# A change to a kernel

A Trainium2 kernel in raw Bass. Each change is traced through the code before it is run; then its result is given, and at the end why.

## The inputs

From the reference program:

~~~python
kernel_name = 'mk_flamingo_gated_d2_seqx_r4_fb84e5'
~~~

The reference program's inputs, by name, type and shape:

~~~text
x: float32 [16, 100, 512]
ctx_512: float32 [16, 361, 128]
g_xattn: float32 [2]
g_ffn: float32 [2]
L0_xattn_Wq: float32 [2048, 512]
L0_xattn_w_kc_q: float32 [16, 128, 384]
L0_xattn_w_kc_kv: float32 [16, 128, 128]
L0_xattn_W_qr: float32 [16, 384, 64]
L0_xattn_W_kr: float32 [16, 128, 64]
L0_xattn_Wo: float32 [512, 2048]
L0_ffn_w_gate: float32 [2048, 512]
L0_ffn_w_up: float32 [2048, 512]
L0_ffn_w_down: float32 [512, 2048]
L1_xattn_Wq: float32 [512, 512]
L1_xattn_Wkv_expand: float32 [1024, 128]
L1_xattn_Wout: float32 [512, 512]
L1_ffn_Wr: float32 [512, 7]
L1_ffn_br: float32 [7]
L1_ffn_gate_bias: float32 [7]
L1_ffn_Wup: float32 [7, 512, 512]
L1_ffn_bup: float32 [7, 512]
L1_ffn_Wgate: float32 [7, 512, 512]
L1_ffn_bgate: float32 [7, 512]
L1_ffn_Wdown: float32 [7, 512, 512]
L1_ffn_bdown: float32 [7, 512]
L1_ffn_Wsu: float32 [512, 512]
L1_ffn_bsu: float32 [512]
L1_ffn_Wsg: float32 [512, 512]
L1_ffn_bsg: float32 [512]
L1_ffn_Wsd: float32 [512, 512]
L1_ffn_bsd: float32 [512]
~~~

## The kernel

This version passes the check below. Parts that the changes do not touch are left out, as marked.

~~~python
from contextlib import ExitStack
import concourse.bass as bass
from concourse import mybir
from concourse.alu_op_type import AluOpType as ALU
F32 = mybir.dt.float32
F32R = mybir.dt.float32r
BF16 = mybir.dt.bfloat16
ACT = mybir.ActivationFunctionType
AX = mybir.AxisListType
B, S, D = 16, 100, 512
L, DC = 361, 128
LE = L + L % 2
KC = D // 128
EPS = 1e-5
H0, DK, CQ, R = 16, 128, 384, 64
PAIRS = H0 // 2
CB = CQ // 128
LC, LCN = 121, 3
HB = B // 2
# ... lines 20 to 36 left out
        self.rstd = self.sbuf("rstd", [S, B])
        self.nmr = self.sbuf("minus_mean_rstd", [S, B])
        self.stats = self.sbuf("bn_stats", [S, B, 6])
        self.std = self.sbuf("std", [S, B])
        self.ps = ctx.enter_context(nc.psum_tensor("banks", [128, 8, 512], F32))
# ... lines 42 to 56 left out
        self.rstd = core.sem(tag + "_rstd")
# ... lines 58 to 84 left out
def latent_attention(core, half, x_in, ctx_in, g_x, g_f, w_pack, rope_q, rope_k, first):
    nc, ps = core.nc, core.ps
# ... lines 87 to 89 left out
    with ExitStack() as own:
# ... lines 91 to 114 left out
        raw = flat[0:LC, 0:HB * LCN * DC].rearrange("p (b c d) -> p b c d", b=HB, c=LCN)
        trigk = wts[1][0:LC, 0:2 * LCN * DC].rearrange("p (t c d) -> p t c d", t=2, c=LCN)
        turned = wts[1][0:LC, 2 * LCN * DC:4 * LCN * DC].rearrange("p (i c d) -> p i c d", i=2, c=LCN)
        xn = [wts[1][0:S, 4 * LCN * DC + i * D:4 * LCN * DC + (i + 1) * D] for i in range(2)]
        ns = NormSems(core, tag)
# ... lines 120 to 122 left out
        turn, kv_roped = sem("turn"), sem("kv_roped")
        kv_t, kv_high, kv_low = sem("kv_transposed"), sem("kv_high"), sem("kv_low")
        normed, x_t, x_high, x_low = sem("normed"), sem("x_transposed"), sem("x_high"), sem("x_low")
# ... lines 126 to 130 left out
        with nc.Block() as block:
# ... lines 132 to 166 left out
            def _(pool):
# ... lines 168 to 179 left out
                pool.wait_ge(tabs, 32 if not first else 64)
                pool.wait_ge(kv_loaded, 16 * LCN)
                half_d = DC // 2
                for i in range(HB):
                    t = turned[:, i % 2]
                    pool.tensor_tensor(kv[:, i], raw[:, i], trigk[:, 0], ALU.mult).then_inc(turn, 1)
                    pool.tensor_tensor(t[:, :, 0:half_d], raw[:, i, :, half_d:DC],
                                       trigk[:, 1, :, 0:half_d], ALU.mult).then_inc(turn, 1)
                    pool.tensor_tensor(t[:, :, half_d:DC], raw[:, i, :, 0:half_d],
                                       trigk[:, 1, :, half_d:DC], ALU.mult).then_inc(turn, 1)
                    pool.wait_ge(turn, 3 * (i + 1))
                    pool.tensor_tensor(kv[:, i], kv[:, i], t, ALU.add).then_inc(kv_roped, 1)
            def low_parts(dve, i):
                dve.wait_ge(x_high, i + 1)
                dve.tensor_tensor(xtl[:, :, i * S:(i + 1) * S],
                                  ps[:, i % 2, 0:KC * S].rearrange("p (k s) -> p k s", k=KC),
                                  xth[:, :, i * S:(i + 1) * S].bitcast(F32), ALU.subtract).then_inc(x_low, 1)
                dve.wait_ge(kv_high, i + 1)
                dve.tensor_tensor(kvl[:, i, 0:L], ps[:, 2 + i % 2, 0:L], kvh[:, i, 0:L].bitcast(F32),
                                  ALU.subtract).then_inc(kv_low, 1)
            @block.vector
            def _(dve):
                if first:
                    dve.wait_ge(x_loaded, 16)
                norm_stats_dve(dve, core, ns, tiles)
                for i, t in enumerate(tiles):
                    if i >= 2:
                        dve.wait_ge(x_t, i - 1)
                    dve.tensor_scalar(xn[i % 2], core.x[:, t, :], core.rstd[:, t:t + 1],
                                      core.nmr[:, t:t + 1], ALU.mult, ALU.add).then_inc(normed, 1)
                    if i >= 1:
                        low_parts(dve, i - 1)
                for k, (w, high, low) in enumerate(parts0):
                    dve.wait_ge(w_high, k + 1)
                    dve.tensor_tensor(low, w, high.bitcast(F32), ALU.subtract).then_inc(w_split, 1)
                low_parts(dve, HB - 1)
            @block.tensor
            def _(pe):
                if first:
                    pe.wait_ge(ident_zero, 2)
                for i in range(HB):
# ... lines 221 to 223 left out
                    for k in range(KC):
                        mm = pe.transpose(ps[:, i % 2, k * S:(k + 1) * S], xn[i % 2][:, k * 128:(k + 1) * 128],
                                          core.ident[0:S, 0:S])
                    mm.then_inc(x_t, 1)
# ... lines 228 to 265 left out
        with nc.Block() as block:
            @block.sync
            def _(sp):
                sp.dma_start(wts[1][:], w_pack[1]).then_inc(w_in[1], 16)
                with sp.Fori(1, PAIRS // 2) as i:
                    for par in range(2):
                        n = i * 2 + par
                        sp.wait_ge(k_psum, (n - 1) * UNITS)
                        sp.dma_start(wts[par][:], w_pack[n]).then_inc(w_in[par], 16)
            @block.gpsimd
            def _(pool):
                def split(n, i, par):
# ... lines 278 to 280 left out
                    pool.tensor_tensor(wqh[:].rearrange("p k c -> p (k c)"), w["q"],
                                       core.zero[:, 0:1].to_broadcast([128, KC * 256]), ALU.add).then_inc(w_high, 1)
                    pool.wait_ge(w_high, n * 2 + 1)
                    pool.tensor_tensor(wql[:].rearrange("p k c -> p (k c)"), w["q"],
                                       wqh[:].rearrange("p k c -> p (k c)").bitcast(F32),
                                       ALU.subtract).then_inc(w_split, 1)
                    pool.wait_ge(b_psum, n * UNITS * CB)
                    pool.tensor_tensor(wch[:], w["kc"], core.zero[:, 0:1].to_broadcast([128, 2 * CQ]),
                                       ALU.add).then_inc(w_high, 1)
                    pool.wait_ge(w_high, n * 2 + 2)
                    pool.tensor_tensor(wcl[:], w["kc"], wch[:].bitcast(F32),
                                       ALU.subtract).then_inc(w_split, 1)
# ... lines 293 to 297 left out
            def _(pe):
                def project(n, u, blocks=range(KC)):
                    run, h = u // 2, u % 2
                    if u >= 2 and 0 in blocks:
                        pe.wait_ge(a_low, n * UNITS + u - 1)
                    for k in blocks:
                        xs = slice(run * NT, (run + 1) * NT)
                        wc = slice(h * 128, (h + 1) * 128)
# ... lines 306 to 308 left out
                    if KC - 1 in blocks:
                        mm.then_inc(a_psum, 1)
                def widen(n, u, c):
                    h, k = u % 2, u * CB + c
                    if c == 0:
                        pe.wait_ge(a_low, n * UNITS + u + 1)
                    if k >= 2:
                        pe.wait_ge(b_done, (n * UNITS * CB + k - 1) * 2)
                    wc = slice(h * CQ + c * 128, h * CQ + (c + 1) * 128)
                    for j, (a, b) in enumerate(((wch, qh), (wch, ql), (wcl, qh))):
                        mm = pe.matmul(ps[:, B_BANKS[k % 2], 0:NT], a[:, wc], b[:, u % 2, :],
                                       start=(j == 0), stop=(j == 2))
                    mm.then_inc(b_psum, 1)
                def narrow(n, run, w, part, parts):
                    steps = [(v, c) for c in range(CB) for v in range(2)]
                    each = len(steps) // parts
                    if part == 0:
                        pe.wait_ge(b_done, (n * UNITS + 2 * run + 2) * CB * 2)
                    for j in range(part * each, (part + 1) * each):
                        v, c = steps[j]
                        for h in range(2):
                            mm = pe.matmul(ps[h * R:(h + 1) * R, C_BANKS[run], 0:NT], w["r"][:, v, c, h, :],
                                           roped[:, h, v, c, :], start=(j == 0), stop=(j == 2 * CB - 1),
                                           skip_group_check=True)
                        if j == 2 * CB - 1:
                            mm.then_inc(c_psum, 1)
                        elif run == 0 and v == 1:
                            mm.then_inc(c_block, 1)
# ... lines 337 to 344 left out
                def scores(n, j):
# ... lines 346 to 349 left out
                    qs = slice(b * S, (b + 1) * S)
# ... lines 351 to 388 left out
                def pair(n, i, par, last=False):
# ... lines 390 to 393 left out
                    widen(n, 0, 0)
                    widen(n, 0, 1)
                    project(n, 2, lo)
                    widen(n, 0, 2)
                    project(n, 2, hi)
                    widen(n, 1, 0)
                    widen(n, 1, 1)
                    project(n, 3, lo)
                    widen(n, 1, 2)
                    project(n, 3, hi)
                    widen(n, 2, 0)
                    widen(n, 2, 1)
                    narrow(n, 0, w, 0, 1)
                    widen(n, 2, 2)
                    wout(w, 0)
                    absorb(n, 0, w)
                    widen(n, 3, 0)
                    wout(w, 1)
                    for s in range(SLOTS):
                        if s < ITEMS:
                            scores(n, s)
                        if s in WIDEN_LAST:
                            widen(n, 3, 1 + WIDEN_LAST.index(s))
# ... lines 417 to 422 left out
                        if s in NARROW:
                            narrow(n, 1, w, NARROW.index(s), len(NARROW))
                        if 2 <= s < ITEMS + 2:
                            turn_probs(n, s - 2)
                        if s in AHEAD and not last:
# ... lines 428 to 434 left out
                pair(PAIRS - 1, PAIRS // 2 - 1, 1, last=True)
            @block.scalar
            def _(act):
# ... lines 438 to 450 left out
                def wout_high(n, h):
                    act.wait_ge(m_psum, n * 2 + h + 1)
                    act.activation(mh[:, h, :], ps[:, 4 + h, :], ACT.Copy,
                                   scale=core.gates[:, 0:1]).then_inc(m_high, 1)
                def pair(n, last=False, early=True):
# ... lines 456 to 462 left out
                    for s in range(SLOTS):
                        if s < ITEMS:
# ... lines 465 to 467 left out
                            act.activation(prob[:, s % 4, 0:L], ps[0:S, s % 2, 0:L], ACT.Exp,
                                           bias=nmax[:, s % 4:s % 4 + 1],
                                           accum_out=sums[:, s % 4:s % 4 + 1]).then_inc(s_exp, 1)
# ... lines 471 to 492 left out
                        if s in AHEAD and not last:
# ... lines 494 to 500 left out
                pair(PAIRS - 1, last=True, early=False)
            @block.vector
            def _(dve):
                def low(n, u):
                    dve.wait_ge(a_high, n * UNITS + u + 1)
                    dve.tensor_tensor(ql[:, u % 2, :], ps[:, u % 2, 0:NT], qh[:, u % 2, :].bitcast(F32),
                                      ALU.subtract).then_inc(a_low, 1)
                def rope(n, u, c):
# ... lines 509 to 515 left out
                    for v in range(2):
                        dve.tensor_tensor(
# ... lines 518 to 520 left out
                            ALU.mult).then_inc(b_done, 1)
                def qk_low(n, run, h):
                    dve.wait_ge(k_high, n * UNITS + 2 * run + h + 1)
                    rs = slice(run * NT, (run + 1) * NT)
                    dve.tensor_tensor(kl[:, h, rs], ps[:, K_BANKS[run][h], 0:NT],
                                      kh[:, h, rs].bitcast(F32), ALU.subtract).then_inc(k_low, 1)
                def wout_low(n, h):
                    dve.wait_ge(m_high, n * 2 + h + 1)
                    dve.scalar_tensor_tensor(out=ml[:, h, :], in0=ps[:, 4 + h, :],
                                             scalar=core.gates[:, 0:1], in1=mh[:, h, :].bitcast(F32),
                                             op0=ALU.mult, op1=ALU.subtract).then_inc(m_low, 1)
                def pair(n, last=False):
# ... lines 533 to 545 left out
                    for s in range(SLOTS):
                        if s < ITEMS:
                            dve.wait_ge(s_psum, n * ITEMS + s + 1)
                            dve.tensor_reduce(nmax[:, s % 4:s % 4 + 1], ps[0:S, s % 2, 0:L], AX.X, ALU.max,
                                              negate=True).then_inc(s_max, 1)
                        if 1 <= s < ITEMS + 1:
                            j = s - 1
                            dve.wait_ge(s_exp, n * ITEMS + j + 1)
                            dve.reciprocal(rsum[:, j % 4:j % 4 + 1], sums[:, j % 4:j % 4 + 1]).then_inc(s_rec, 1)
                            dve.wait_ge(s_rec, n * ITEMS + j + 1)
                            dve.tensor_scalar(prob[:, j % 4, 0:L], prob[:, j % 4, 0:L],
                                              rsum[:, j % 4:j % 4 + 1], None, ALU.mult).then_inc(s_norm, 1)
                        if s in WIDEN_LAST:
                            rope(n, 3, 1 + WIDEN_LAST.index(s))
                        if s in (MIX - 2, MIX - 1):
                            wout_low(n, s - MIX + 2)
                        if s in (ABSORB + 1, ABSORB + 2):
                            qk_low(n, 1, s - ABSORB - 1)
                        if s in range(MIX, MIX + ITEMS, 2):
                            b = (s - MIX) // 2
                            dve.wait_ge(v_high, n * HB + b + 1)
                            dve.tensor_tensor(cl[:, b % 2, :, :].rearrange("p h s -> p (h s)"),
                                              ps[:, V_BANK, 0:2 * S],
                                              ch[:, b % 2, :, :].rearrange("p h s -> p (h s)").bitcast(F32),
                                              ALU.subtract).then_inc(v_low, 1)
                        if s in range(OUT, OUT + ITEMS, 2):
                            b = (s - OUT) // 2
                            dve.wait_ge(o_psum, n * HB + b + 1)
                            x = core.x[:, b0 + b, :]
                            dve.tensor_tensor(x, x, ps[0:S, O_BANK, :], ALU.add).then_inc(o_add, 1)
                        if s in AHEAD and not last:
                            low(n + 1, AHEAD.index(s))
                low(0, 0)
                low(0, 1)
                with dve.Fori(0, PAIRS // 2 - 1) as i:
                    for par in range(2):
                        pair(i * 2 + par)
                pair(PAIRS - 2)
                pair(PAIRS - 1, last=True)
DI = 2048
IC = DI // 128
NC = DI // 512
ROUND = 12582912.0
W_COUNT = float(DI * D)
def quantised_ffn(core, w_ffn):
    nc, ps = core.nc, core.ps
    tag = "qf_"
    GATE, UP, DOWN = range(3)
    with ExitStack() as own:
        def sb(name, shape, dt=F32):
            return core.sbuf(tag + name, shape, dt, own)
        def sem(name):
            return core.sem(tag + name)
        raw = sb("raw_weights", [128, 2, KC * DI])
        wq = sb("sign_weights", [128, 3, KC * DI], BF16)
        xqt = sb("x_quant_t", [128, KC, B * S], BF16)
        wsum, wscale, winv = sb("w_abs_sums", [128, 3]), sb("w_scale", [128, 3]), sb("w_inverse", [128, 3])
        ones = sb("ones", [128, 128])
        identb = sb("identity_bf16", [128, 128], BF16)
        rnd = sb("rounder", [128, 1])
        xmax, xscale, xinv = sb("x_max", [S, B]), sb("x_scale", [S, B]), sb("x_inverse", [S, B])
        gscale, uscale = sb("gate_scale", [S, B]), sb("up_scale", [S, B])
        hmax, hscale, hinv = sb("h_max", [S, 2]), sb("h_scale", [S, 2]), sb("h_inverse", [S, 2])
        oscale = sb("out_scale", [S, 2])
        dscale = sb("down_scale", [128, 1])
# ... lines 611 to 618 stand in the diff
        w_abs, w_tot, w_inv, w_small = sem("w_abs"), sem("w_total"), sem("w_inv"), sem("w_small")
        w_up, w_clip, w_done = sem("w_scaled"), sem("w_clipped"), sem("w_done")
        n_done, n_max, n_small, n_mul, n_q = sem("normed"), sem("x_absmax"), sem("x_small"), sem("x_scaled"), sem("x_quant")
        x_t, x_done = sem("x_transposed"), sem("x_t_out")
        scales = sem("scales")
        def psb(t):
            return ps[:, t % 2, :].bitcast(BF16)[:, 0:KC * S].rearrange("p (k s) -> p k s", k=KC)
# ... lines 626 to 656 stand in the diff
                small = [0]
                def chain(ins):
                    small[0] += 1
                    ins.then_inc(w_small, 1)
                    dve.wait_ge(w_small, small[0])
                def inverse(m):
                    dve.wait_ge(w_tot, m + 1)
                    chain(dve.tensor_scalar(wscale[:, m:m + 1], ps[:, 5 + m, 0:1], 1.0 / W_COUNT, EPS,
# ... lines 665 to 709 stand in the diff
                                  ALU.mult).then_inc(scales, 1)
# ... lines 711 to 730 stand in the diff
        t_psum, t_out = sem("h_t_psum"), sem("h_t_out")
        o_psum, o_add = sem("out_psum"), sem("out_added")
        def pst(half):
            return ps[:, 4 + half, :].bitcast(BF16)[:, 0:IC // 2 * S].rearrange("p (k s) -> p k s", k=IC // 2)
# ... lines 735 to 742 stand in the diff
                            for k in range(KC):
                                mm = pe.matmul(ps[0:S, bank + c % 2, :], xqt[:, k, bass.ds(t * S, S)],
# ... lines 745 to 751 stand in the diff
                            pe.wait_ge(t_out, t * 2 + half - 1)
                        for k in range(IC // 2):
                            i = half * (IC // 2) + k
# ... lines 755 to 772 stand in the diff
                def own_scale(t, par):
                    act.copy(gs[:, par:par + 1], gscale[:, bass.ds(t, 1)]).then_inc(gs_ready, 1)
                def widen(t, par, c):
                    act.wait_ge(gs_ready, t + 1)
                    act.wait_ge(g_psum, t * NC + c + 1)
                    act.activation(h[:, par, c * 512:(c + 1) * 512], ps[0:S, c % 2, :], ACT.Silu,
                                   scale=gs[:, par:par + 1]).then_inc(g_out, 1)
                def turn(t, par):
# ... lines 781 to 801 stand in the diff
                    for c in range(NC):
                        cs = slice(c * 512, (c + 1) * 512)
                        dve.wait_ge(u_psum, t * NC + c + 1)
                        dve.wait_ge(g_out, t * NC + c + 1)
                        dve.scalar_tensor_tensor(out=h[:, par, cs], in0=ps[0:S, 2 + c % 2, :],
                                                 scalar=uscale[:, bass.ds(t, 1)], in1=h[:, par, cs],
                                                 op0=ALU.mult, op1=ALU.mult).then_inc(u_out, 1)
                def quantise(t, par):
                    k = slice(par, par + 1)
                    dve.wait_ge(u_out, t * NC + NC)
                    dve.tensor_reduce(hmax[:, k], h[:, par, :], AX.X, ALU.max,
                                      apply_absolute_value=True).then_inc(h_max, 1)
                    dve.wait_ge(h_max, t + 1)
                    dve.tensor_scalar(hscale[:, k], hmax[:, k], 1.0 / 127.0, EPS,
                                      ALU.mult, ALU.add).then_inc(h_small, 1)
                    dve.wait_ge(h_small, t * 3 + 1)
                    dve.reciprocal(hinv[:, k], hscale[:, k]).then_inc(h_small, 1)
                    dve.tensor_scalar(oscale[:, k], hscale[:, k], dscale[0:S, 0:1], None,
                                      ALU.mult).then_inc(h_small, 1)
                    dve.wait_ge(h_small, t * 3 + 3)
                    dve.tensor_scalar(h[:, par, :], h[:, par, :], hinv[:, k], ROUND,
                                      ALU.mult, ALU.add).then_inc(h_mul, 1)
                    dve.wait_ge(h_mul, t + 1)
                    dve.tensor_scalar(hq[:, par, :], h[:, par, :], ROUND, 127.0,
                                      ALU.subtract, ALU.min).then_inc(h_q, 1)
                def add(t, par):
                    dve.wait_ge(o_psum, t + 1)
                    x = core.x[:, bass.ds(t, 1), :].rearrange("p t d -> p (t d)")
                    dve.scalar_tensor_tensor(out=x, in0=ps[0:S, 6 + par, :], scalar=oscale[:, par:par + 1],
                                             in1=x, op0=ALU.mult, op1=ALU.add).then_inc(o_add, 1)
                widen(0, 0)
                quantise(0, 0)
                widen(1, 1)
                quantise(1, 1)
                with dve.Fori(0, B // 2 - 1) as i:
                    for par in range(2):
                        t = i * 2 + par
                        widen(t + 2, par)
                        add(t, par)
                        quantise(t + 2, par)
                add(B - 2, 0)
                add(B - 1, 1)
H1 = 16
HD = D // H1
HPB = 128 // HD
A_Q, A_O, A_K, A_V = 0, KC * D, 2 * KC * D, 2 * KC * D + D
A_ALL = A_V + D
FAR = -3.0e38
def causal_attention(core, ctx_in, w_att):
    nc, ps = core.nc, core.ps
    tag = "ca_"
    with ExitStack() as own:
# ... lines 854 to 858 left out
        wqh, wql = sb("wq_high", [128, KC, D], F32R), sb("wq_low", [128, KC, D], F32R)
        woh, wol = sb("wo_high", [128, KC, D], F32R), sb("wo_low", [128, KC, D], F32R)
        lat = sb("latents", [S, B, DC])
        xn = sb("xn", [S, 2, D])
# ... lines 863 to 867 left out
        v = sb("values", [S, 2, D])
# ... lines 869 to 873 left out
        ns = NormSems(core, tag)
        w_in, l_in, mask_zero, consts = sem("weights_in"), sem("latents_in"), sem("mask_zero"), sem("consts")
        w_high, w_low = sem("weights_high"), sem("weights_low")
        normed, x_t, x_high, x_low = sem("normed"), sem("x_transposed"), sem("x_high"), sem("x_low")
# ... lines 878 to 888 left out
        with nc.Block() as block:
            @block.sync
            def _(sp):
                sp.dma_start(w[:], w_att).then_inc(w_in, 16)
                sp.dma_start(lat[:], ctx_in[:, 0:S, :].rearrange("b p d -> p b d")).then_inc(l_in, 16)
# ... lines 894 to 901 left out
            def _(act):
                norm_stats_act(act, core, ns, range(B))
            @block.vector
            def _(dve):
                norm_stats_dve(dve, core, ns, range(B))
                dve.wait_ge(w_in, 16)
                for k, (high, low, at) in enumerate(((wqh, wql, A_Q), (woh, wol, A_O))):
                    hv, lv = (a[:].rearrange("p k d -> p (k d)") for a in (high, low))
                    dve.tensor_copy(hv, w[:, at:at + KC * D]).then_inc(w_high, 1)
                    dve.wait_ge(w_high, k + 1)
                    dve.tensor_tensor(lv, w[:, at:at + KC * D], hv.bitcast(F32), ALU.subtract).then_inc(w_low, 1)
                dve.wait_ge(l_in, 16)
        with nc.Block() as block:
            @block.tensor
            def _(pe):
# ... lines 917 to 928 left out
                def turn(g, j):
                    pe.wait_ge(s_norm, g * ITEMS + j + 1)
                    if j >= 2:
                        pe.wait_ge(t_out, g * ITEMS + j - 1)
                    for h in range(HPB):
                        mm = pe.transpose(ps[0:S, 2 + j % 2, h * S:(h + 1) * S], p[:, j % 4, h, :],
                                          core.ident[0:S, 0:S])
                    mm.then_inc(t_psum, 1)
# ... lines 937 to 955 left out
                with pe.Fori(0, B // GB) as g:
                    for t in range(GB):
# ... lines 958 to 960 left out
                        for k in range(KC):
                            mm = pe.transpose(ps[:, t % 2, k * S:(k + 1) * S], xn[:, t % 2, k * 128:(k + 1) * 128],
                                              core.ident[0:S, 0:S])
                        mm.then_inc(x_t, 1)
# ... lines 965 to 985 left out
                    for s in range(SLOTS):
# ... lines 987 to 990 left out
                        if 3 <= s < ITEMS + 3:
                            turn(g, s - 3)
# ... lines 993 to 997 left out
            def _(act):
                with act.Fori(0, B // GB) as g:
                    for t in range(GB):
                        act.wait_ge(x_t, g * GB + t + 1)
# ... lines 1002 to 1005 left out
                    for c in range(KC):
                        act.wait_ge(q_psum, g * KC + c + 1)
                        act.activation(qt[:, c].rearrange("p b s -> p (b s)"), ps[:, 4 + c % 2, 0:NT], ACT.Copy,
                                       scale=float(HD) ** -0.5).then_inc(q_out, 1)
                    for c in range(KC):
                        act.wait_ge(k_psum, g * KC + c + 1)
                        for h in range(HPB):
                            hp = slice(h * HD, (h + 1) * HD)
                            act.copy(kt[hp, :, c, h, :],
                                     ps[hp, c % 2, 0:NT].rearrange("p (b s) -> p b s", b=GB)).then_inc(k_out, 1)
                    for s in range(SLOTS):
# ... lines 1017 to 1028 left out
                        if s >= PV_AT and (s - PV_AT) % KC == 0:
# ... lines 1030 to 1033 left out
                            act.activation(oh[:, b % 2].rearrange("p c s -> p (c s)"), ps[:, 5, 0:KC * S],
                                           ACT.Copy, scale=core.gates[:, 1:2]).then_inc(m_high, 1)
            @block.gpsimd
            def _(pool):
                with pool.Fori(0, B // GB) as g:
                    for s in range(ITEMS + 2):
                        if s >= 2:
                            k = (s - 2) % 4
                            pool.wait_ge(s_rec, g * ITEMS + s - 1)
                            pool.tensor_tensor(p[:, k], p[:, k], rs[:, k].unsqueeze(2).to_broadcast([S, HPB, S]),
                                               ALU.mult).then_inc(s_norm, 1)
                        if s < ITEMS:
                            k = s % 4
                            pool.wait_ge(s_max, g * ITEMS + s + 1)
                            pool.tensor_tensor(p[:, k], p[:, k], mx[:, k].unsqueeze(2).to_broadcast([S, HPB, S]),
                                               ALU.subtract).then_inc(s_sub, 1)
            @block.vector
            def _(dve):
                with dve.Fori(0, B // GB) as g:
                    for t in range(GB):
                        if t >= 2:
                            dve.wait_ge(x_t, g * GB + t - 1)
                        at = g * GB + t
                        dve.tensor_scalar(xn[:, t % 2, :], core.x[:, bass.ds(at, 1), :].rearrange("p t d -> p (t d)"),
                                          core.rstd[:, bass.ds(at, 1)], core.nmr[:, bass.ds(at, 1)],
                                          ALU.mult, ALU.add).then_inc(normed, 1)
                        if t == 0:
                            dve.tensor_copy(lats[:], lat[:, bass.ds(g * GB, GB), :]).then_inc(l_now, 1)
                        if t >= 1:
                            dve.wait_ge(x_high, g * GB + t)
                            dve.tensor_tensor(xtl[:, :, (t - 1) * S:t * S],
                                              ps[:, (t - 1) % 2, 0:KC * S].rearrange("p (k s) -> p k s", k=KC),
                                              xth[:, :, (t - 1) * S:t * S].bitcast(F32), ALU.subtract).then_inc(x_low, 1)
                    dve.wait_ge(x_high, g * GB + GB)
                    dve.tensor_tensor(xtl[:, :, (GB - 1) * S:],
                                      ps[:, (GB - 1) % 2, 0:KC * S].rearrange("p (k s) -> p k s", k=KC),
                                      xth[:, :, (GB - 1) * S:].bitcast(F32), ALU.subtract).then_inc(x_low, 1)
                    for s in range(SLOTS):
                        if 2 <= s < ITEMS + 2:
# ... lines 1073 to 1075 left out
                            dve.tensor_reduce(sm[:, k], p[:, k], AX.X, ALU.add).then_inc(s_sum, 1)
                            dve.wait_ge(s_sum, g * ITEMS + j + 1)
                            dve.reciprocal(rs[:, k], sm[:, k]).then_inc(s_rec, 1)
                        if s < ITEMS:
                            k = s % 4
                            dve.wait_ge(s_psum, g * ITEMS + s + 1)
                            dve.tensor_tensor(p[:, k], ps[0:S, s % 2, 0:NT].rearrange("p (h s) -> p h s", h=HPB),
                                              mask[:].unsqueeze(1).to_broadcast([S, HPB, S]),
                                              ALU.add).then_inc(s_mask, 1)
                            dve.wait_ge(s_mask, g * ITEMS + s + 1)
                            dve.tensor_reduce(mx[:, k], p[:, k], AX.X, ALU.max).then_inc(s_max, 1)
# ... lines 1087 to 1090 left out
                        if s >= PV_AT and (s - PV_AT) % KC == 0:
                            b = (s - PV_AT) // KC
                            dve.wait_ge(m_high, g * GB + b + 1)
                            dve.scalar_tensor_tensor(out=ol[:, b % 2].rearrange("p c s -> p (c s)"),
                                                     in0=ps[:, 5, 0:KC * S], scalar=core.gates[:, 1:2],
                                                     in1=oh[:, b % 2].rearrange("p c s -> p (c s)").bitcast(F32),
                                                     op0=ALU.mult, op1=ALU.subtract).then_inc(m_low, 1)
                        if s >= OUT_AT and (s - OUT_AT) % KC == 0:
# ... lines 1099 to 1101 left out
                            dve.tensor_tensor(x, x, ps[0:S, 6 + b % 2, :], ALU.add).then_inc(o_add, 1)
E = 7
EA = E + 1
MATS = 3
UP, GATE, DOWN = range(MATS)
def expert_ffn(core, w_exp, b_exp, b_down, w_router, b_router, order):
    nc, ps = core.nc, core.ps
    tag = "ex_"
    with ExitStack() as own:
# ... lines 1111 to 1115 left out
        raw = sb("raw_weights", [128, MATS, KC * D])
        wh, wl = sb("weights_high", [128, MATS, KC * D], F32R), sb("weights_low", [128, MATS, KC * D], F32R)
        bias, bias_now = sb("biases", [128, EA, 2, KC]), sb("biases_now", [128, 2, KC])
# ... lines 1119 to 1124 left out
        xn = [flat[0:S, i * D:(i + 1) * D] for i in range(2)]
        sgf, gmf = sg[:].rearrange("p k n -> p (k n)"), gm[:].rearrange("p k n -> p (k n)")
        bd = gmf[0:EA, 0:D]
# ... lines 1128 to 1133 left out
        one, two, hit = sb("first", [S, B, E]), sb("second", [S, B, E]), sb("hit", [S, B, E])
        top = sb("top", [S, B])
        ns = NormSems(core, tag)
# ... lines 1137 to 1139 left out
        normed, x_t, x_high, x_low = sem("normed"), sem("x_transposed"), sem("x_high"), sem("x_low")
# ... lines 1141 to 1147 left out
        def load(sp, e, m):
            sp.dma_start(raw[:, m, :], w_exp[e, m]).then_inc(w_in[m], 16)
        with nc.Block() as block:
            @block.sync
            def _(sp):
                for dst, src in ((wr, w_router), (bias[:], b_exp), (bd, b_down),
                                 (br[:].rearrange("p a e -> p (a e)"), b_router.rearrange("(o a) e -> o (a e)", o=1).to_broadcast([S, 2 * E])),
                                 (seq[:], order.rearrange("(o e) -> o e", o=1).to_broadcast([S, E]))):
                    sp.dma_start(dst, src).then_inc(small_in, 16)
                for m in range(MATS):
                    load(sp, 0, m)
            @block.scalar
            def _(act):
                norm_stats_act(act, core, ns, range(B))
                for t in range(B):
                    act.wait_ge(x_t, t + 1)
# ... lines 1164 to 1172 left out
            def _(dve):
                norm_stats_dve(dve, core, ns, range(B))
                for t in range(B):
                    if t >= 2:
                        dve.wait_ge(x_t, t - 1)
                    dve.tensor_scalar(xn[t % 2], core.x[:, t, :], core.rstd[:, t:t + 1],
                                      core.nmr[:, t:t + 1], ALU.mult, ALU.add).then_inc(normed, 1)
                    if t >= 1:
                        dve.wait_ge(x_high, t)
                        dve.tensor_tensor(xtl[:, :, (t - 1) * S:t * S],
                                          ps[:, (t - 1) % 2, 0:KC * S].rearrange("p (k s) -> p k s", k=KC),
                                          xth[:, :, (t - 1) * S:t * S].bitcast(F32), ALU.subtract).then_inc(x_low, 1)
                    if t == 1:
# ... lines 1186 to 1188 left out
                        dve.tensor_tensor(wrl[:], wr, wrh[:].bitcast(F32), ALU.subtract).then_inc(r_split, 1)
                dve.wait_ge(x_high, B)
                dve.tensor_tensor(xtl[:, :, (B - 1) * S:],
                                  ps[:, (B - 1) % 2, 0:KC * S].rearrange("p (k s) -> p k s", k=KC),
                                  xth[:, :, (B - 1) * S:].bitcast(F32), ALU.subtract).then_inc(x_low, 1)
# ... lines 1194 to 1202 left out
                step(dve.tensor_tensor(logit[:], ps[0:S, 2, 0:B * EA].rearrange("p (t e) -> p t e", t=B)[:, :, 0:E],
                                       br[:, 0, :].unsqueeze(1).to_broadcast(wide), ALU.add))
                step(dve.tensor_tensor(biased[:], logit[:], br[:, 1, :].unsqueeze(1).to_broadcast(wide), ALU.add))
                for which in (one, two):
                    step(dve.tensor_reduce(top[:], biased[:], AX.X, ALU.max))
# ... lines 1208 to 1217 left out
                dve.tensor_tensor(hit[:], logit[:], tops, ALU.subtract).then_inc(d_exp, 1)
# ... lines 1219 to 1223 left out
                dve.tensor_tensor(pg[:, :, 0:E], hit[:], tops, ALU.mult).then_inc(pg_done, 1)
                dve.tensor_scalar(pg[:, :, E:EA], pg[:, :, E:EA], core.gates[0:S, 3:4], None,
                                  ALU.mult).then_inc(pg_done, 1)
                for t in range(B):
                    dve.wait_ge(b_psum, t + 1)
                    dve.tensor_tensor(core.x[:, t, :], core.x[:, t, :], ps[0:S, 4 + t % 4, :],
                                      ALU.add).then_inc(b_add, 1)
# ... lines 1231 to 1266 left out
        with nc.Block() as block:
# ... lines 1268 to 1317 left out
            def _(act):
# ... lines 1319 to 1321 left out
                def expert(e, last=False):
                    for r in range(RUNS):
# ... lines 1324 to 1326 left out
                        for c in range(KC):
                            act.wait_ge(u_psum, base + c + 1)
                            act.activation(uh[:, c, :], ps[:, c % 2, 0:NT], ACT.Identity,
                                           bias=bias_now[:, UP, c:c + 1]).then_inc(u_high, 1)
# ... lines 1331 to 1334 left out
                        for c in range(KC + 1):
                            if c < KC:
# ... lines 1337 to 1339 left out
                                act.activation(sg[:, c % 2, :], ps[:, 2 + c % 2, 0:NT], ACT.Silu,
                                               bias=bias_now[:, GATE, c:c + 1]).then_inc(g_silu, 1)
# ... lines 1342 to 1417 left out
        core = Core(nc, ctx)
# ... lines 1419 to 1432 left out
def layouts(np, inputs):
    a = {k: np.asarray(v) for k, v in inputs.items()}
    arrays = {k: np.ascontiguousarray(a[k]) for k in ("x", "ctx_512", "g_xattn", "g_ffn")}
    wq = a["L0_xattn_Wq"].reshape(PAIRS, 256, KC, 128).transpose(0, 3, 2, 1).reshape(PAIRS, 128, -1)
# ... lines 1437 to 1457 left out
    blocks = lambda w: w.reshape(-1, 128, w.shape[1]).transpose(1, 0, 2).reshape(128, -1)
# ... lines 1459 to 1465 left out
    bias = np.stack([np.concatenate([a["L1_ffn_" + n], a["L1_ffn_" + m][None]], 0)
# ... lines 1467 to 1486 left out
~~~

## The check

Each version is built for the chip and then run in the instruction-level simulator with its race detector on. The run must end, and the outputs must be finite and agree with the reference within bounds. A version can fail by a data race, a semaphore race, a deadlock, NaN or inf, wrong values, a read of memory that it has not written, or a refusal by the build. The simulator fills memory that was never written with NaN and refuses most reads of bytes that still belong to an earlier tile.

## Change 1, to the kernel above

~~~diff
--- before.py
+++ after.py
@@ -611,8 +611,10 @@
         h = sb("hidden", [S, 2, DI])
         hq = sb("hidden_quant", [S, 2, DI], BF16)
         hqt = sb("hidden_quant_t", [128, 2, IC, S], BF16)
-        xn = [h[:, i, 0:D] for i in range(2)]
-        xq = [hq[:, i, 0:D] for i in range(2)]
+        XG = DI // D
+        xn = [h[:, i, :].rearrange("p (t d) -> p t d", t=XG) for i in range(2)]
+        xq = [hq[:, i, :].rearrange("p (t d) -> p t d", t=XG) for i in range(2)]
+        HALF = KC * DI // 2
         ns = NormSems(core, tag)
         loaded = [sem(f"w_loaded{i}") for i in range(3)]
         consts = sem("consts")
@@ -626,31 +628,55 @@
         with nc.Block() as block:
             @block.sync
             def _(sp):
-                for m in range(3):
-                    if m == 2:
-                        sp.wait_ge(w_done, 1)
-                    sp.dma_start(raw[:, m % 2, :], w_ffn[m]).then_inc(loaded[m], 16)
+                for m in range(2):
+                    sp.dma_start(raw[:, m, :], w_ffn[m]).then_inc(loaded[m], 16)
+                for p in range(2):
+                    sp.wait_ge(w_done, p + 1)
+                    hs = slice(p * HALF, (p + 1) * HALF)
+                    sp.dma_start(raw[:, 0, hs], w_ffn[2][:, hs]).then_inc(loaded[2], 16)
             @block.gpsimd
             def _(pool):
                 pool.memset(ones[:], 1.0).then_inc(consts, 1)
                 pool.memset(rnd[:], ROUND).then_inc(consts, 1)
                 pool.tensor_copy(identb[:], core.ident[:]).then_inc(consts, 1)
+                pool.wait_ge(ns.rstd, 6)
+                for g in range(B // XG):
+                    if g >= 2:
+                        pool.wait_ge(n_q, g - 1)
+                    for k in range(XG):
+                        t = g * XG + k
+                        pool.tensor_scalar(xn[g % 2][:, k, :], core.x[:, t, :], core.rstd[:, t:t + 1],
+                                           core.nmr[:, t:t + 1], ALU.mult, ALU.add).then_inc(n_done, 1)
             @block.scalar
             def _(act):
                 norm_stats_act(act, core, ns, range(B))
                 act.wait_ge(consts, 3)
-                for m in range(2):
-                    act.wait_ge(loaded[m], 16)
-                    act.activation(wq[:, m, :], raw[:, m, :], ACT.Abs,
+                def weight_sum(m):
+                    act.wait_ge(loaded[m], 16 * (1 + m // 2))
+                    act.activation(wq[:, m, :], raw[:, m % 2, :], ACT.Abs,
                                    accum_out=wsum[:, m:m + 1]).then_inc(w_abs, 1)
-                for m in range(3):
+                def weight_round(m):
                     act.wait_ge(w_inv, m + 1)
-                    act.activation(raw[:, m % 2, :], raw[:, m % 2, :], ACT.Identity, bias=rnd[:, 0:1],
-                                   scale=winv[:, m:m + 1]).then_inc(w_up, 1)
-                    if m == 0:
-                        act.wait_ge(loaded[2], 16)
-                        act.activation(wq[:, 2, :], raw[:, 0, :], ACT.Abs,
-                                       accum_out=wsum[:, 2:3]).then_inc(w_abs, 1)
+                    for p in range(2):
+                        hs = slice(p * HALF, (p + 1) * HALF)
+                        act.activation(raw[:, m % 2, hs], raw[:, m % 2, hs], ACT.Identity, bias=rnd[:, 0:1],
+                                       scale=winv[:, m:m + 1]).then_inc(w_up, 1)
+                def x_round(g):
+                    act.wait_ge(n_small, 2 * g + 2)
+                    for k in range(XG):
+                        t = g * XG + k
+                        act.activation(xn[g % 2][:, k, :], xn[g % 2][:, k, :], ACT.Identity,
+                                       bias=rnd[0:S, 0:1], scale=xinv[:, t:t + 1]).then_inc(n_mul, 1)
+                weight_sum(0)
+                weight_round(0)
+                x_round(0)
+                x_round(1)
+                weight_sum(1)
+                weight_round(1)
+                x_round(2)
+                x_round(3)
+                weight_sum(2)
+                weight_round(2)
             @block.vector
             def _(dve):
                 norm_stats_dve(dve, core, ns, range(B))
@@ -665,45 +691,52 @@
                                             ALU.mult, ALU.add))
                     dve.reciprocal(winv[:, m:m + 1], wscale[:, m:m + 1]).then_inc(w_inv, 1)
                 def quantise(m):
-                    dve.wait_ge(w_up, m + 1)
-                    dve.tensor_scalar(raw[:, m % 2, :], raw[:, m % 2, :], ROUND - 1.0, ROUND + 1.0,
-                                      ALU.max, ALU.min).then_inc(w_clip, 1)
-                    dve.wait_ge(w_clip, m + 1)
-                    dve.tensor_scalar(wq[:, m, :], raw[:, m % 2, :], ROUND, None,
-                                      ALU.subtract).then_inc(w_done, 1)
+                    for p in range(2):
+                        hs, k = slice(p * HALF, (p + 1) * HALF), 2 * m + p + 1
+                        dve.wait_ge(w_up, k)
+                        dve.tensor_scalar(raw[:, m % 2, hs], raw[:, m % 2, hs], ROUND - 1.0, ROUND + 1.0,
+                                          ALU.max, ALU.min).then_inc(w_clip, 1)
+                        dve.wait_ge(w_clip, k)
+                        dve.tensor_scalar(wq[:, m, hs], raw[:, m % 2, hs], ROUND, None,
+                                          ALU.subtract).then_inc(w_done, 1)
+                def x_scales(g):
+                    gt = slice(g * XG, (g + 1) * XG)
+                    dve.wait_ge(n_done, (g + 1) * XG)
+                    dve.tensor_reduce(xmax[:, gt], xn[g % 2], AX.X, ALU.max,
+                                      apply_absolute_value=True).then_inc(n_max, 1)
+                    dve.wait_ge(n_max, g + 1)
+                    dve.tensor_scalar(xscale[:, gt], xmax[:, gt], 1.0 / 127.0, EPS,
+                                      ALU.mult, ALU.add).then_inc(n_small, 1)
+                    dve.wait_ge(n_small, 2 * g + 1)
+                    dve.reciprocal(xinv[:, gt], xscale[:, gt]).then_inc(n_small, 1)
+                def x_quantise(g):
+                    dve.wait_ge(n_mul, (g + 1) * XG)
+                    if g >= 2:
+                        dve.wait_ge(x_t, (g - 1) * XG)
+                    dve.tensor_scalar(xq[g % 2], xn[g % 2], ROUND, 127.0,
+                                      ALU.subtract, ALU.min).then_inc(n_q, 1)
+                def x_turned(g):
+                    for t in range(g * XG, (g + 1) * XG):
+                        dve.wait_ge(x_t, t + 1)
+                        dve.tensor_copy(xqt[:, :, t * S:(t + 1) * S], psb(t)).then_inc(x_done, 1)
+                x_scales(0)
+                x_scales(1)
                 inverse(0)
+                quantise(0)
+                x_quantise(0)
+                x_quantise(1)
+                x_turned(0)
+                x_turned(1)
                 inverse(1)
-                quantise(0)
-                for t in range(B):
-                    k = t % 2
-                    if t >= 2:
-                        dve.wait_ge(n_mul, t - 1)
-                    dve.tensor_scalar(xn[k], core.x[:, t, :], core.rstd[:, t:t + 1],
-                                      core.nmr[:, t:t + 1], ALU.mult, ALU.add).then_inc(n_done, 1)
-                    dve.wait_ge(n_done, t + 1)
-                    dve.tensor_reduce(xmax[:, t:t + 1], xn[k], AX.X, ALU.max,
-                                      apply_absolute_value=True).then_inc(n_max, 1)
-                    dve.wait_ge(n_max, t + 1)
-                    dve.tensor_scalar(xscale[:, t:t + 1], xmax[:, t:t + 1], 1.0 / 127.0, EPS,
-                                      ALU.mult, ALU.add).then_inc(n_small, 1)
-                    dve.wait_ge(n_small, 2 * t + 1)
-                    dve.reciprocal(xinv[:, t:t + 1], xscale[:, t:t + 1]).then_inc(n_small, 1)
-                    dve.wait_ge(n_small, 2 * t + 2)
-                    dve.tensor_scalar(xn[k], xn[k], xinv[:, t:t + 1], ROUND, ALU.mult, ALU.add).then_inc(n_mul, 1)
-                    dve.wait_ge(n_mul, t + 1)
-                    if t >= 2:
-                        dve.wait_ge(x_t, t - 1)
-                    dve.tensor_scalar(xq[k], xn[k], ROUND, 127.0, ALU.subtract, ALU.min).then_inc(n_q, 1)
-                    if t >= 1:
-                        dve.wait_ge(x_t, t)
-                        dve.tensor_copy(xqt[:, :, (t - 1) * S:t * S], psb(t - 1)).then_inc(x_done, 1)
-                    if t == 4:
-                        inverse(2)
-                        quantise(1)
-                    if t == 12:
-                        quantise(2)
-                dve.wait_ge(x_t, B)
-                dve.tensor_copy(xqt[:, :, (B - 1) * S:], psb(B - 1)).then_inc(x_done, 1)
+                x_scales(2)
+                x_scales(3)
+                quantise(1)
+                x_quantise(2)
+                x_quantise(3)
+                inverse(2)
+                x_turned(2)
+                x_turned(3)
+                quantise(2)
                 dve.tensor_scalar(gscale[:], xscale[:], wscale[0:S, GATE:GATE + 1], None, ALU.mult).then_inc(scales, 1)
                 dve.tensor_scalar(uscale[:], xscale[:], wscale[0:S, UP:UP + 1], None, ALU.mult).then_inc(scales, 1)
                 dve.tensor_scalar(dscale[:], wscale[:, DOWN:DOWN + 1], core.gates[:, 2:3], None,
@@ -711,20 +744,25 @@
             @block.tensor
             def _(pe):
                 pe.wait_ge(consts, 3)
-                for m in range(2):
+                def total(m):
                     pe.wait_ge(w_abs, m + 1)
                     pe.matmul(ps[:, 5 + m, 0:1], ones[:], wsum[:, m:m + 1], start=True, stop=True).then_inc(w_tot, 1)
-                for t in range(B):
-                    pe.wait_ge(n_q, t + 1)
-                    if t >= 2:
-                        pe.wait_ge(x_done, t - 1)
-                    for k in range(KC):
-                        mm = pe.transpose(psb(t)[:, k, :], xq[t % 2][:, k * 128:(k + 1) * 128],
-                                          identb[0:S, 0:S])
-                    mm.then_inc(x_t, 1)
-                    if t == 3:
-                        pe.wait_ge(w_abs, 3)
-                        pe.matmul(ps[:, 7, 0:1], ones[:], wsum[:, 2:3], start=True, stop=True).then_inc(w_tot, 1)
+                def turn_x(g):
+                    pe.wait_ge(n_q, g + 1)
+                    for t in range(g * XG, (g + 1) * XG):
+                        if t >= 2:
+                            pe.wait_ge(x_done, t - 1)
+                        for k in range(KC):
+                            mm = pe.transpose(psb(t)[:, k, :], xq[g % 2][:, t % XG, k * 128:(k + 1) * 128],
+                                              identb[0:S, 0:S])
+                        mm.then_inc(x_t, 1)
+                total(0)
+                turn_x(0)
+                turn_x(1)
+                total(1)
+                turn_x(2)
+                total(2)
+                turn_x(3)
         gs, gs_ready = sb("gate_scale_of_tile", [S, 2]), sem("gate_scale_ready")
         g_psum, u_psum, g_out, u_out = sem("gate_psum"), sem("up_psum"), sem("gate_out"), sem("up_out")
         h_max, h_small, h_mul, h_q = sem("h_absmax"), sem("h_small"), sem("h_scaled"), sem("h_quant")
@@ -735,8 +773,8 @@
         with nc.Block() as block:
             @block.tensor
             def _(pe):
-                def widen(t, first=False):
-                    for c in range(NC):
+                def widen(t, blocks=range(NC), first=False):
+                    for c in blocks:
                         for m, bank, psum, read in ((GATE, 0, g_psum, g_out), (UP, 2, u_psum, u_out)):
                             if c >= 2 or not first:
                                 pe.wait_ge(read, t * NC + c - 1)
@@ -745,7 +783,7 @@
                                                wq[:, m, k * DI + c * 512:k * DI + (c + 1) * 512],
                                                start=(k == 0), stop=(k == KC - 1))
                             mm.then_inc(psum, 1)
-                def narrow(t, par, first=False):
+                def turn(t, par, first=False):
                     pe.wait_ge(h_q, t + 1)
                     for half in range(2):
                         if not first:
@@ -755,18 +793,23 @@
                             mm = pe.transpose(pst(half)[:, k, :], hq[:, par, i * 128:(i + 1) * 128],
                                               identb[0:S, 0:S])
                         mm.then_inc(t_psum, 1)
+                def narrow(t, par):
                     pe.wait_ge(t_out, t * 2 + 2)
                     for i in range(IC):
                         mm = pe.matmul(ps[0:S, 6 + par, :], hqt[:, par, i, :], wq[:, DOWN, i * D:(i + 1) * D],
                                        start=(i == 0), stop=(i == IC - 1))
                     mm.then_inc(o_psum, 1)
-                widen(0, True)
-                widen(1)
-                narrow(0, 0, True)
+                def tile(t, par, first=False):
+                    widen(t, range(NC - 1))
+                    turn(t - 1, 1 - par, first)
+                    widen(t, range(NC - 1, NC))
+                    narrow(t - 1, 1 - par)
+                widen(0, first=True)
+                tile(1, 1, True)
                 with pe.Fori(0, B // 2 - 1) as i:
                     for par in range(2):
-                        widen(i * 2 + par + 2)
-                        narrow(i * 2 + par + 1, 1 - par)
+                        tile(i * 2 + par + 2, par)
+                turn(B - 1, 1)
                 narrow(B - 1, 1)
             @block.scalar
             def _(act):
@@ -781,21 +824,20 @@
                     for half in range(2):
                         act.wait_ge(t_psum, t * 2 + half + 1)
                         act.copy(hqt[:, par, half * (IC // 2):(half + 1) * (IC // 2), :], pst(half)).then_inc(t_out, 1)
-                def tile(t, par, last=False):
-                    turn(t, par)
-                    if not last:
-                        own_scale(t + 2, par)
-                        for c in range(NC):
-                            widen(t + 2, par, c)
-                for t in range(2):
-                    own_scale(t, t)
-                    for c in range(NC):
-                        widen(t, t, c)
+                def tile(t, par):
+                    own_scale(t, par)
+                    for c in range(NC - 1):
+                        widen(t, par, c)
+                    turn(t - 1, 1 - par)
+                    widen(t, par, NC - 1)
+                own_scale(0, 0)
+                for c in range(NC):
+                    widen(0, 0, c)
+                tile(1, 1)
                 with act.Fori(0, B // 2 - 1) as i:
                     for par in range(2):
-                        tile(i * 2 + par, par)
-                for t in (B - 2, B - 1):
-                    tile(t, t % 2, True)
+                        tile(i * 2 + par + 2, par)
+                turn(B - 1, 1)
             @block.vector
             def _(dve):
                 def widen(t, par):
~~~

### Trace

1. The diff, hunk by hunk.
- Buffers: `xn` and `xq` become views `[S, 4, 512]` of `h[:, i, :]` and `hq[:, i, :]` (XG = 2048/512 = 4); HALF = 4·2048/2 = 4096.
- Sync: matrix 2 arrives in two half loads into `raw[:, 0]`, both on `loaded[2]`, gated by `w_done` 1 and 2.
- Pool: takes over normalising x, gated by `ns.rstd` 6 and `n_q`, raising `n_done`.
- Scalar: `weight_sum`, `weight_round` in halves, and `x_round`, in a new order.
- Vector: `quantise` in halves; `x_scales`, `x_quantise`, `x_turned` per group of four tiles, in a new order with `inverse`.
- PE: `total(m)` and `turn_x(g)`, interleaved; banks 0 and 1 through `psb`, banks 5 to 7 for totals.
- Second block: PE and Scalar split `narrow` into `turn` and `narrow`, and shift the tile order.

2. Views. `h[:, i, :]` has 2048 elements per partition, so "p (t d) -> p t d" with t=4 gives 4 × 512. `tensor_reduce` along X writes `[S, 4]` into `xmax[:, gt]`, also four wide. The shapes agree, and no buffer grows.

3. Half loads. Does the load of half p overwrite bytes still in use? Its wait `sp.wait_ge(w_done, p + 1)` is met by `quantise(0)` at k = 1 and 2, whose last read of that half is the subtract that raises `w_done`. The earlier readers of the half precede it through `w_up` and `w_clip`. The reader waits `16 * (1 + m // 2)` = 32 for m = 2, the total of both loads, so their sharing one semaphore is harmless: the Trainium skill's DMA page says only the full count shows landed data, and 32 is that count.

4. Pool writes. Group 2 reuses `xn[0]` after `n_q` ≥ 1, raised by `x_quantise(0)`, the last reader of group 0; group 3 waits for 2. `n_done` reaches 4, 8, 12, 16, and `x_scales(g)` waits `(g + 1) * XG`, the same numbers. All operands are SBUF, which matters because the skill's GPSIMD page gives that engine no PSUM. How many increments `ns.rstd` gets is in left-out lines; the constant 6 cannot be checked here.

5. Counts. `n_small` gets two per group; `x_round(g)` waits 2g + 2: 2, 4, 6, 8. `n_mul` gets four per group; `x_quantise(g)` waits 4, 8, 12, 16. `w_up`, two per matrix, matches k = 2m + p + 1: 1, 2, then 3, 4, then 5, 6. Reuse of `xq`: group 2 waits `x_t` ≥ 4, and group 3 waits `x_t` ≥ 8, which are the transposes of groups 0 and 1. These close.

6. Order across the engines, first trip. Vector: `x_scales(0)`, `x_scales(1)`, `inverse(0)`. That needs `w_tot` 1 from PE `total(0)`, which needs `w_abs` 1 from `weight_sum(0)`; both come first on their queues. `weight_round(0)` follows, then `quantise(0)`; `x_round(0)` and `x_round(1)` give `n_mul` 8; `x_quantise(0)`, `x_quantise(1)` give `n_q` 2.
PE `turn_x(0)` writes tiles 0 and 1, and tile 2 waits `x_done` ≥ 1. Vector by then is in `x_turned(0)`, which supplies it. Tiles 2 to 7 alternate with the copies; at the end `x_t` = 8, `x_done` = 8.

7. Middle trip. PE `total(1)` needs `w_abs` 2; Scalar reaches `weight_sum(1)` after `x_round(1)`, so `w_tot` becomes 2. Vector `inverse(1)` passes, then `x_scales(2)` and `x_scales(3)` (Pool has `n_q` 2, so `n_done` reaches 16). Scalar goes through `weight_round(1)`, `x_round(2)`, `x_round(3)`; Vector through `quantise(1)`, `x_quantise(2)`, `x_quantise(3)`. `n_q` = 4. No wait is left open up to here.

8. Next trip: can PE get through `turn_x(2)` while Vector stands at its next line? Vector's order is `x_quantise(3)`, `inverse(2)`, `x_turned(2)`. `inverse(2)` begins with `dve.wait_ge(w_tot, m + 1)`, that is `w_tot` ≥ 3. The third increment of `w_tot` is in `total(2)`, which PE issues after `turn_x(2)`.
Inside `turn_x(2)`, with `x_done` = 8:
- t = 8 waits `x_done` ≥ 7: passes.
- t = 9 waits `x_done` ≥ 8: passes.
- t = 10 waits `x_done` ≥ 9: not met.
The ninth `x_done` increment is the copy of tile 8 in `x_turned(2)`, which Vector reaches only after `inverse(2)`.

9. Does anything break that ring? `x_done` is raised only in `x_turned`; groups 0 and 1 give 4 + 4 = 8, and groups 2 and 3 stand after `inverse(2)`. `w_tot` is raised only in `total`; two have run. A wait at the head of an in-order queue holds what follows it, so neither PE nor Vector passes. Scalar's `weight_sum(2)` can complete (`loaded[2]` = 32, `w_abs` = 3), yet that helps nothing, because PE stands before the matmul that would use it. The ring is PE at t = 10 → Vector `x_turned(2)` → `inverse(2)` → PE `total(2)` → PE at t = 10. It does not depend on timing. The removed code avoided it: tile copies came inside the t loop, and the total for matrix 2 came after tile 3 on PE while `inverse(2)` came at t = 4.

10. Second block, briefly. PE `tile(1, 1, True)` runs `widen` for blocks 0 to 2, `turn(0, 0)`, block 3, `narrow(0, 0)`; Scalar matches with three widens, `turn(0, 0)` and the last widen. Vector runs `widen(0)`, `quantise(0)`, then `widen(1)`, so `h_q` 1 does not need PE to get past `turn`. No ring shows there, but the run does not reach it.

11. Weighing. The unseen `ns.rstd` total is a possible fault only. The ring in steps 8 and 9 is certain on every schedule, and it is in the printed lines. The forecast is that the first block never ends: PE waits for `x_done` 9 while Vector waits for `w_tot` 3.

Verdict before the run: it deadlocks (chance of passing: 2 in 100).

### Result

The version deadlocked.

~~~text
DeadlockException: Deadlock detected!
simulate(): machine quiescent with 39 timeline(s) still parked — deadlock:
  core 0 I-8029: parked on SemWait { wait: SyncWait { sync_type: semaphore, id: 110, ant_name: Some("qf_w_inv"), wait_mode: sem_ge_imm, wait_value: Some(3), wait_reg: None }, receive_overhead_ns: 8 }
  core 0 I-8169: parked on SemWait { wait: SyncWait { sync_type: semaphore, id: 109, ant_name: Some("qf_w_total"), wait_mode: sem_ge_imm, wait_value: Some(3), wait_reg: None }, receive_overhead_ns: 7 }
[cut]
~~~

## Trying a fix

Steps 8 and 9 found this fault. Scalar's `weight_round(2)` is parked on `qf_w_inv` 3 and Vector's `inverse(2)` on `qf_w_total` 3; PE's `x_done` 9 is not among the lines printed before the cut. Placing `inverse(2)` between the two `x_turned` calls follows PE's order.

~~~diff
--- before.py
+++ after.py
@@ -734,6 +734,6 @@
                 x_quantise(2)
                 x_quantise(3)
+                x_turned(2)
                 inverse(2)
-                x_turned(2)
                 x_turned(3)
                 quantise(2)
~~~

`x_turned(2)` now supplies `x_done` 9 to 12, so PE finishes `turn_x(2)`, issues `total(2)` and raises `w_total` to 3. `inverse(2)` then passes, while `turn_x(3)` starts with `x_done` already at 12. No count changes. `weight_sum(2)` does not depend on the moved call, so no new ring appears. The remaining risk is the second block, which the deadlock hid, and the unseen total behind `ns.rstd` 6; the printed counts of the second block close. Chance of passing: 90 in 100.

The patched version passed the check.

The run ended and its outputs agreed with the reference, so the second block is now checked too; the patched version was not run on a chip. The swap cures the fault with no added wait. `inverse(2)` no longer precedes the copies of group 2. By the printed waits, issuing `total(2)` before `turn_x(2)` on PE would break the ring too; that was not run. The forecast's "`x_done` already at 12" is not assured: `turn_x(2)` ends on a wait for 10, and t = 12 waits for 11.

## Why change 1 failed

The deciding rule comes from the code: each of two in-order queues put a wait before the increment that the other needed. Before the change, Vector had copied tiles 0 to 3 when it reached `inverse(2)` at t = 4, and PE issued the matching total right after tile 3, whose transpose waited only for `x_done` 2.

On a chip. It would hang too, since the Trainium skill's page on debugging hangs lists an unsatisfiable set of semaphore waits as a cause.

The trace in hindsight. Steps 8 and 9 decided the case, and they hold. One detail of step 1 is false, without effect on the verdict: only PE splits `narrow`; Scalar already had `turn` and is only reordered. Step 4 left open how far `ns.rstd` counts; the patched version keeps `pool.wait_ge(ns.rstd, 6)` and ended its run, so the wait is met there. Step 10 looked at the second block, which the failing run did not reach; the patched version runs it through to the end.

To carry over. When per-tile work is regrouped and reordered on two engines that exchange a ping-pong buffer (here `psb`), list each queue's waits and increments in the new order and check that the copy freeing the buffer does not stand behind a wait on a result that the other engine issues only after needing that buffer.
